# A change to a kernel

A Trainium2 kernel in raw Bass. Each change is traced through the code before it is run; then its result is given, and at the end why.

## The inputs

The reference program's inputs, by name, type and shape:

~~~text
L0_attn_x: float32 [8, 256, 128]
L0_attn_Wqa: float32 [128, 64]
L0_attn_Wqb: float32 [64, 128]
L0_attn_Wkva: float32 [128, 32]
L0_attn_Wkvb: float32 [32, 64]
L0_attn_Wout: float32 [128, 128]
L0_attn_bout: float32 [128]
L0_ffn_wqkv: float32 [2, 128, 1536]
L0_ffn_q_scale: float32 [2, 64]
L0_ffn_k_scale: float32 [2, 64]
L0_ffn_wo: float32 [2, 512, 128]
L0_ffn_ln_g: float32 [2, 128]
L0_ffn_ln_b: float32 [2, 128]
L0_ffn_w1: float32 [2, 128, 682]
L0_ffn_b1: float32 [2, 682]
L0_ffn_w2: float32 [2, 341, 128]
L0_ffn_b2: float32 [2, 128]
~~~

## The kernel

This version passes the check below. Parts that the changes do not touch are left out, as marked.

~~~python
import numpy as np
import concourse.bass as bass
from concourse import mybir
from contextlib import ExitStack
FP32 = mybir.dt.float32
BF16 = mybir.dt.bfloat16
ALU = mybir.AluOpType
ACT = mybir.ActivationFunctionType
AX = mybir.AxisListType
PARTS = 128
BATCH, SEQ, DIM = 8, 256, 128
TILES = SEQ // PARTS
# ... lines 13 to 16 left out
A_QK = A_HEADS + A_KV
A_SCALE = A_D ** -0.5
SPLIT = 3
A_STACK = SPLIT * SPLIT * A_D
DEPTH, HEADS, HD = 2, 8, 64
WINDOW = 64
INNER = HEADS * HD
PAIRS = HEADS // 2
QK_SCALE = 8.0
HID = int(DIM * 4 * 2 / 3)
HCH = [(c, min(PARTS, HID - c)) for c in range(0, HID, PARTS)]
# ... lines 28 to 33 left out
C_ID = 0
C_MA = C_ID + PARTS
# ... lines 36 to 41 left out
def shape_constants():
# ... lines 43 to 49 left out
    q1, k1 = q + PARTS, np.arange(B1K)[None, :] + WINDOW
# ... lines 51 to 64 left out
    scale = base[None, :] ** ((t - f(SEQ // 2)) / f(WINDOW // 2))[:, None]
# ... lines 66 to 71 left out
ONE = 1
class Own:
    def __init__(self, eng, sem, per):
        self.eng, self.sem, self.per, self.n, self.base = eng, sem, per, 0, 0
    def begin(self, index):
        self.base, self.n = index * self.per, 0
    def end(self):
        assert self.n == self.per, (self.sem.name, self.n, self.per)
# ... lines 80 to 83 left out
def build_program(nc, a, out):
    ctx = ExitStack()
    with ctx:
        def sb(name, shape, dt=FP32):
            return ctx.enter_context(nc.sbuf_tensor(name, shape, dt))
# ... lines 89 to 93 left out
        ident = const[:, C_ID:C_MA]
# ... lines 95 to 103 left out
        x_all = sb("x_all", [PARTS, BATCH, TILES, DIM])
        xT = sb("xT", [PARTS, BATCH, SEQ])
# ... lines 106 to 120 left out
        xnT = sb("xnT", [PARTS, SEQ])
# ... lines 122 to 127 left out
        qkT_a = sb("qkT_a", [A_STACK, A_QK, SEQ], BF16)
        p_a = sb("p_a", [PARTS, A_HEADS, PARTS + SEQ])
# ... lines 130 to 133 left out
        pT_a = sb("pT_a", [PARTS, 4, PARTS + SEQ])
        o_a = sb("o_a", [PARTS, TILES, DIM])
        oT_a = sb("oT_a", [PARTS, SEQ])
# ... lines 137 to 142 left out
        wqkv = sb("wqkv", [PARTS, 3 * INNER])
        wo = sb("wo", [PARTS, PAIRS, DIM])
        scales = sb("scales", [PARTS, 2, HD])
        tab_c = sb("tab_c", [PARTS, TILES, 2, HD])
        tab_s = sb("tab_s", [PARTS, TILES, 2, HD])
        hT = sb("hT", [PARTS, SEQ])
# ... lines 149 to 166 stand in the diff
        w2 = sb("w2", [PARTS, NCH, DIM])
        b1 = sb("b1", [PARTS, 2, NCH])
        b2 = sb("b2", [PARTS, 1])
        ln_g = sb("ln_g", [PARTS, 1])
        ln_b = sb("ln_b", [PARTS, 1])
        hTf = sb("hTf", [PARTS, 2, SEQ])
# ... lines 173 to 190 left out
        def S(name):
            if name not in names:
                names[name] = sem(name)
            return names[name]
# ... lines 195 to 200 left out
        USES_A = [(0, 0, 8), (1, 0, 4), (1, 4, 4), (0, 8, 8), (1, 8, 4), (1, 12, 4)]
# ... lines 202 to 207 left out
        def p_slice_a(qt, h):
            return p_a[:, h, 0:PARTS] if qt == 0 else p_a[:, h, PARTS:PARTS + SEQ]
        USES_B = [(0, (0, 2, 4, 6)), (0, (1, 3, 5, 7)), (1, (0, 2)), (1, (1, 3)), (1, (4, 6)), (1, (5, 7))]
        NUB = len(USES_B)
        sc_b = [full(2), full(3), full(4)]
        pj = bank[0]
        pt_b = [full(5), full(6)]
# ... lines 215 to 222 stand in the diff
        @block.sync
        def _(e):
            e.dma_start(const[:, :], a["consts"]).then_inc(ld_c, 16)
            e.dma_start(x_all[:, 0, :, :], a["L0_attn_x"][0].rearrange("(t p) d -> p t d", p=PARTS)).then_inc(ld_x0, 16)
            e.dma_start(wqa[:, :], a["L0_attn_Wqa"]).then_inc(ld_w, 16)
# ... lines 228 to 232 left out
            e.dma_start(x_all[:, 1:BATCH, :, :],
                        a["L0_attn_x"][1:BATCH].rearrange("b (t p) d -> p b t d", p=PARTS)).then_inc(ld_x, 16)
            with e.Fori(0, DEPTH) as l:
                e.wait_ge(S("b_y"), ONE + l * BATCH)
                plain(e)
                one = bass.ds(l, 1)
                e.dma_start(wqkv[:, :], a["L0_ffn_wqkv"][one, :, :].rearrange("o p n -> p (o n)")).then_inc(ld_att, 16)
                e.dma_start(wo[:, :, :], a["L0_ffn_wo"][one, :, :].rearrange("o (c p) n -> p (o c) n", p=PARTS)).then_inc(ld_att, 16)
                e.dma_start(scales[:, 0, :], a["L0_ffn_q_scale"][one, :].broadcast_to([PARTS, HD])).then_inc(ld_att, 16)
                e.dma_start(scales[:, 1, :], a["L0_ffn_k_scale"][one, :].broadcast_to([PARTS, HD])).then_inc(ld_att, 16)
                e.wait_ge(S("f_x"), ONE + l * GROUPS)
                plain(e)
                e.dma_start(w1[:, :], a["L0_ffn_w1"][one, :, :].rearrange("o p n -> p (o n)")).then_inc(ld_ffn, 16)
                w2l = a["L0_ffn_w2"][one, :, :]
                b1l = a["L0_ffn_b1"][one, :]
                for c, (h0, n) in enumerate(HCH):
                    e.dma_start(w2[0:n, c, :], w2l[:, h0:h0 + n, :].rearrange("o p n -> (o p) n")).then_inc(ld_ffn, 16)
                    for half in range(2):
                        col = half * HID + h0
                        e.dma_start(b1[0:n, half, c:c + 1], b1l[:, col:col + n].rearrange("o p -> p o")).then_inc(ld_ffn, 16)
                e.dma_start(b2[:, :], a["L0_ffn_b2"][one, :].rearrange("o p -> p o")).then_inc(ld_ffn, 16)
                e.dma_start(ln_g[:, :], a["L0_ffn_ln_g"][one, :].rearrange("o p -> p o")).then_inc(ld_ffn, 16)
                e.dma_start(ln_b[:, :], a["L0_ffn_ln_b"][one, :].rearrange("o p -> p o")).then_inc(ld_ffn, 16)
            with e.Fori(0, GROUPS) as g:
# ... lines 257 to 262 left out
        def _(t):
            for name in ("a_xnT a_qkv a_st a_sc a_pT a_pv a_oT a_y a_h0T b_qk b_vp b_trT b_sc b_pT b_pv b_y f_h f_ty f_up "
# ... lines 265 to 268 left out
            t.transpose(full(0)[0:A_QL, 0:PARTS], wqa[:, :], ident)
            t.transpose(full(0)[0:A_KVL, PARTS:2 * PARTS], wkva[:, :], ident).then_inc(S("w_t"), 1)
# ... lines 271 to 274 left out
            def a_norm_t(b, first=False):
                t.wait_ge(S("a_xn"), ONE + b + 1)
                if not first:
                    t.wait_ge(S("a_h0T_out"), ONE + b - 1)
                for n in range(TILES):
                    m = t.transpose(misc_a[:, n * PARTS:(n + 1) * PARTS], xn[:, n, :], ident)
# ... lines 281 to 287 left out
            def a_stack_t(b):
                t.wait_ge(S("a_stack"), ONE + b + 1)
                k = 0
                for n in range(TILES):
                    for h0 in range(0, A_QK, 8):
                        hs = min(8, A_QK - h0)
# ... lines 294 to 298 left out
                        dst = pt_a[k % 2].bitcast(BF16)
# ... lines 300 to 304 left out
            def a_scores(b, u):
                qt, h0, nh = USES_A[u]
# ... lines 307 to 310 left out
                dst = sc_a[u % 2]
                per = 512 // keys_a(qt)
                mask = mask_a0 if qt == 0 else mask_a1
                for half in range(2):
                    m = t.matmul(dst[:, half * 512:half * 512 + 512], ident_h[:, :],
                                 mask[:, :, :].rearrange("p a b -> p (a b)") if qt == 0 else
                                 mask[:, :, :, :].rearrange("p a c b -> p (a c b)"), start=True, stop=False,
                                 skip_group_check=True)
                    for i in range(per):
                        h = h0 + half * per + i
                        c = half * 512 + i * keys_a(qt)
                        m = t.matmul(dst[:, c:c + keys_a(qt)], qkT_a[:, h, qt * PARTS:(qt + 1) * PARTS],
                                     qkT_a[:, A_HEADS + h // A_GROUP, 0:keys_a(qt)], start=False, stop=True,
                                     skip_group_check=True)
                m.then_inc(S("a_sc"), 1)
            def a_turn_p(b, h):
# ... lines 327 to 335 left out
                dst = pt_a[h % 2]
# ... lines 337 to 339 left out
            def a_values(b, h):
# ... lines 341 to 346 left out
                for qt in range(TILES):
                    for kb in range(qt + 1):
                        blk = qt + kb
                        m = t.matmul(ov_a[:, qt * DIM + h * A_D:qt * DIM + (h + 1) * A_D],
                                     pT_a[:, h % 4, blk * PARTS:(blk + 1) * PARTS],
                                     v_a[:, kb, kv * A_D:(kv + 1) * A_D], start=(kb == 0), stop=(kb == qt))
                m.then_inc(S("a_pv"), 1)
            def a_out(b, more):
                t.wait_ge(S("a_o"), ONE + b + 1)
                if more:
# ... lines 357 to 359 left out
                for n in range(TILES):
                    m = t.transpose(misc_a[:, n * PARTS:(n + 1) * PARTS], o_a[:, n, :], ident)
# ... lines 362 to 367 left out
            def a_h0(b):
                t.wait_ge(S("a_h0"), ONE + b + 1)
                for n in range(TILES):
                    m = t.transpose(misc_a[:, n * PARTS:(n + 1) * PARTS], z_a[:, n, :], ident)
                m.then_inc(S("a_h0T"), 1)
            def a_body(b, more):
                a_scores(b, 0)
                a_scores(b, 1)
                if more:
# ... lines 377 to 379 left out
                if more:
# ... lines 381 to 394 left out
                if more:
                    a_stack_t(b + 1)
                a_out(b, more)
                a_h0(b)
            t.wait_ge(S("w_ready"), 2)
            a_norm_t(0, first=True)
            a_proj(0)
            a_stack_t(0)
            with t.Fori(0, BATCH - 1) as b:
                a_body(b, True)
            a_body(BATCH - 1, False)
            def b_proj(i, n):
                if n == 0:
                    t.wait_ge(S("b_hT"), ONE + 2 * i + 2)
                    t.wait_ge(S("b_trT_out"), ONE + 4 * i)
                else:
                    t.wait_ge(S("b_rot"), ONE + 2 * i + 1)
                for c in range(2):
                    m = t.matmul(pj[:, c * INNER:(c + 1) * INNER], hT[:, n * PARTS:(n + 1) * PARTS],
                                 wqkv[:, c * INNER:(c + 1) * INNER], start=True, stop=True)
                m.then_inc(S("b_qk"), 1)
            def b_v(i):
                t.wait_ge(S("b_rot"), ONE + 2 * i + 2)
                for n in range(TILES):
# ... lines 419 to 462 stand in the diff
                    t.wait_ge(S("b_x"), ONE + i)
                if p == 2:
                    t.wait_ge(S("b_o"), ONE + 2 * i + 1)
                for kb in range(2):
                    q0 = kb * PARTS
                    for k in range(2):
# ... lines 469 to 475 stand in the diff
                t.wait_ge(S("b_o"), ONE + 2 * i + 2)
# ... lines 477 to 502 stand in the diff
                for n in range(GT):
                    m = t.transpose(lnf[0][:, n * PARTS:(n + 1) * PARTS], hTf[:, n // TILES, (n % TILES) * PARTS:(n % TILES + 1) * PARTS], ident)
                m.then_inc(S("f_h"), 1)
            def f_back_t(i):
                t.wait_ge(S("f_y"), ONE + i + 1)
                t.wait_ge(S("f_yT"), ONE + i)
                for n in range(GT):
                    m = t.transpose(lnf[1][:, n * PARTS:(n + 1) * PARTS], yf[:, n, :], ident)
                m.then_inc(S("f_ty"), 1)
            def f_up(i, c):
                if c == 0:
                    t.wait_ge(S("f_yT"), ONE + i + 1)
                h0, n = HCH[c]
# ... lines 516 to 520 left out
                for half in range(2):
                    col = (1 - half) * HID + h0
                    m = t.matmul(up[half][c % 2][0:n, :], w1[:, col:col + n], yfT[:, :], start=True, stop=True)
                    m.then_inc(S("f_up"), 1)
            def f_down(i, c):
                h0, n = HCH[c]
# ... lines 527 to 532 left out
            def f_body(i, more):
                f_up(i, 0)
                f_up(i, 1)
                if more:
# ... lines 537 to 541 left out
                if more:
                    f_back_t(i + 1)
            with t.Fori(0, DEPTH) as l:
                i0 = l * BATCH
                t.wait_ge(ld_att, l * 64 + 64)
                t.wait_ge(S("a_h0T_out"), ONE + BATCH)
                t.wait_ge(S("f_x"), ONE + l * GROUPS)
# ... lines 549 to 558 stand in the diff
                f_norm_t(g0)
                f_back_t(g0)
                with t.Fori(0, GROUPS - 1) as g:
                    f_body(g0 + g, True)
                f_body(g0 + (GROUPS - 1), False)
            t.wait_ge(S("f_x"), ONE + DEPTH * GROUPS)
            for g in range(GROUPS):
                for n in range(GT):
                    m = t.transpose(full(g)[:, n * PARTS:(n + 1) * PARTS],
                                    xT[:, 2 * g + n // TILES, (n % TILES) * PARTS:(n % TILES + 1) * PARTS], ident)
                m.then_inc(S("last_t"), 1)
        @block.scalar
        def _(s):
            for name in ("a_xnT_out a_st_out a_exp a_pT_act a_oT_out a_h0T_out b_hT b_sq b_v b_trT_out b_exp b_pT_act b_o "
# ... lines 573 to 575 left out
            s.activation(wqaT[:, :], full(0)[0:A_QL, 0:PARTS], ACT.Copy).then_inc(S("w_copied"), 1)
            s.activation(wkvaT[:, :], full(0)[0:A_KVL, PARTS:2 * PARTS], ACT.Copy).then_inc(S("w_copied"), 1)
            s.wait_ge(S("w_prod"), 1)
            s.activation(w_a[:, 0:DIM], full(1)[:, 0:DIM], ACT.Copy).then_inc(S("w_ready"), 1)
            s.activation(w_a[:, DIM:A_W].rearrange("p (c x) -> p c x", c=2),
                         full(1)[:, DIM:A_W].rearrange("p (x c) -> p c x", c=2), ACT.Copy).then_inc(S("w_ready"), 1)
            def a_xnT(b):
                s.wait_ge(S("a_xnT"), ONE + b + 1)
                s.wait_ge(S("a_qkv"), ONE + b)
                s.activation(xnT[:, :], misc_a[:, 0:SEQ], ACT.Copy).then_inc(S("a_xnT_out"), 1)
            def a_stack_out(b):
                k = 0
                for n in range(TILES):
                    for h0 in range(0, A_QK, 8):
                        hs = min(8, A_QK - h0)
# ... lines 591 to 593 left out
                        src = pt_a[k % 2].bitcast(BF16)[0:A_STACK, 0:hs * PARTS].rearrange("p (h q) -> p h q", h=hs)
                        s.activation(qkT_a[:, h0:h0 + hs, n * PARTS:(n + 1) * PARTS], src, ACT.Copy)\
                            .then_inc(S("a_st_out"), 1)
                        k += 1
            def a_exp(b, u):
                qt, h0, nh = USES_A[u]
# ... lines 600 to 603 left out
                nk = keys_a(qt)
                for i in range(nh):
                    m = s.activation(p_slice_a(qt, h0 + i), sc_a[u % 2][:, i * nk:(i + 1) * nk], ACT.Exp,
                                     bias=nm_a[:, qt, h0 + i:h0 + i + 1], scale=A_SCALE,
                                     accum_out=sum_a[:, qt, h0 + i:h0 + i + 1])
                m.then_inc(S("a_exp"), 1)
            def a_pT_out(b, h):
# ... lines 611 to 613 left out
                s.activation(pT_a[:, h % 4, :], pt_a[h % 2][:, 0:PARTS + SEQ], ACT.Copy).then_inc(S("a_pT_act"), 1)
            def a_tail(b):
                s.wait_ge(S("a_oT"), ONE + b + 1)
                s.activation(oT_a[:, :], misc_a[:, 0:SEQ], ACT.Copy).then_inc(S("a_oT_out"), 1)
                s.wait_ge(S("a_h0T"), ONE + b + 1)
                s.activation(xT[:, bass.ds(b, 1), :].rearrange("p o s -> p (o s)"), misc_a[:, 0:SEQ], ACT.Copy)\
                    .then_inc(S("a_h0T_out"), 1)
            def a_body(b, more):
                a_exp(b, 0)
                a_exp(b, 1)
                if more:
# ... lines 625 to 635 left out
                if more:
# ... lines 637 to 640 left out
            with s.Fori(0, BATCH - 1) as b:
                a_body(b, True)
            a_body(BATCH - 1, False)
            def b_hT(i, b):
                s.wait_ge(S("b_vp"), ONE + 2 * i)
                src = xT[:, bass.ds(b, 1), :].rearrange("p o s -> p (o s)")
                s.activation(hT[0:64, :], src[0:64, :], ACT.Copy).then_inc(S("b_hT"), 1)
                s.activation(hT[64:128, 1:SEQ], src[64:128, 0:SEQ - 1], ACT.Copy).then_inc(S("b_hT"), 1)
            def b_sq(i, n):
# ... lines 650 to 679 stand in the diff
                if h >= 4:
                    s.wait_ge(S("b_pv"), ONE + i * PAIRS + h // 2 - 1)
                s.activation(pT_b[:, h % 4, :], pt_b[h % 2][:, 0:PARTS + SEQ], ACT.Copy).then_inc(S("b_pT_act"), 1)
            def b_o(i, k):
                s.wait_ge(S("b_pv"), ONE + i * PAIRS + 2 * k + 2)
# ... lines 685 to 712 stand in the diff
                for n in range(2):
                    s.activation(hTf[0:64, n, :], src[0:64, n, :], ACT.Copy).then_inc(S("f_hT"), 1)
                    s.activation(hTf[64:128, n, 1:SEQ], src[64:128, n, 0:SEQ - 1], ACT.Copy).then_inc(S("f_hT"), 1)
            def f_yT(i):
                s.wait_ge(S("f_ty"), ONE + i + 1)
                s.wait_ge(S("f_up"), ONE + i * (2 * NCH))
                s.activation(yfT[:, :], lnf[1], ACT.Identity, bias=ln_b[:, 0:1], scale=ln_g[:, 0:1])\
                    .then_inc(S("f_yT"), 1)
            def f_gate(i, c):
                h0, n = HCH[c]
                s.wait_ge(S("f_up"), ONE + i * (2 * NCH) + 2 * c + 1)
                s.wait_ge(S("f_act"), ONE + i * NCH)
                s.activation(gate[0:n, c, :], up[0][c % 2][0:n, :], ACT.Gelu, bias=b1[0:n, 1, c:c + 1])\
                    .then_inc(S("f_gate"), 1)
            def f_body(i, g, more):
                if more:
# ... lines 729 to 731 left out
                if more:
                    f_yT(i + 1)
            with s.Fori(0, DEPTH) as l:
                i0 = l * BATCH
                s.wait_ge(S("b_zero"), 2)
                s.wait_ge(S("f_x"), ONE + l * GROUPS)
                s.wait_ge(S("a_h0T_out"), ONE + BATCH)
# ... lines 739 to 749 stand in the diff
                f_hT(g0, 0)
                f_yT(g0)
                with s.Fori(0, GROUPS - 1) as g:
                    f_body(g0 + g, g, True)
                f_body(g0 + (GROUPS - 1), GROUPS - 1, False)
        @block.vector
        def _(v):
            for name in ("a_ve a_xn a_rope a_nm a_pT_dve a_o a_ve2 a_h0 b_tab b_ss b_n2 b_rot b_r8 b_scq b_mx b_nm b_inv "
                         "b_p b_pT_dve b_x f_st f_mv f_ve f_y f_act f_x").split():
# ... lines 759 to 765 stand in the diff
            v.tensor_copy(ident_h[:, :], ident)
            v.tensor_copy(mask_a0[:, :, :], const[:, C_MA:C_MB0].unsqueeze(1).broadcast_to([PARTS, 4, PARTS]))
            v.tensor_copy(mask_a1[:, :, 1, :], const[:, C_MA:C_MB0].unsqueeze(1).broadcast_to([PARTS, 2, PARTS]))
            v.tensor_copy(mask_b0[:, :, :], const[:, C_MB0:C_MB1].unsqueeze(1).broadcast_to([PARTS, 4, PARTS]))
# ... lines 770 to 776 left out
            def a_stats(b, x_loaded):
# ... lines 778 to 780 left out
                src = x_all[:, bass.ds(b, 1), :, :].rearrange("p o t d -> p (o t) d")
                for n in range(TILES):
                    m = v.bn_stats(st[:, n, :], src[:, n, :])
# ... lines 784 to 789 left out
            def a_norm(b):
                src = x_all[:, bass.ds(b, 1), :, :].rearrange("p o t d -> p (o t) d")
                v.wait_ge(S("a_rs"), ONE + b + 1)
                v.wait_ge(S("a_xnT"), ONE + b)
                for n in range(TILES):
                    m = v.tensor_scalar(xn[:, n, :], src[:, n, :], mv[:, n, 0:1], rs1[:, n:n + 1],
                                        ALU.subtract, ALU.mult)
                m.then_inc(S("a_xn"), 1)
            def a_rope(b):
# ... lines 799 to 804 left out
                v.tensor_tensor(rope_c[:, :, :, :], qk, bcast_heads(cos_a, TILES, A_QK, A_D), ALU.mult)
                for k in range(2):
                    v.tensor_tensor(rope_s[:, :, :, k::2], qk[:, :, :, 1 - k::2],
                                    bcast_heads(sin_a[:, :, k::2], TILES, A_QK, A_D // 2), ALU.mult)
                v.tensor_copy(v_new[:, :, :], qkv[:, :, w:A_W]).then_inc(S("a_rope"), 1)
            def a_max(b, u):
                qt, h0, nh = USES_A[u]
# ... lines 812 to 814 left out
                nk = keys_a(qt)
                own_s.step(v.tensor_reduce(mx_a[:, qt, h0:h0 + nh], sc_a[u % 2][:, :].rearrange("p (h k) -> p h k", k=nk),
                                           AX.X, ALU.max))
                v.tensor_scalar(nm_a[:, qt, h0:h0 + nh], mx_a[:, qt, h0:h0 + nh], -A_SCALE, None, ALU.mult)\
                    .then_inc(S("a_nm"), 1)
            def a_pT_out(b, h):
# ... lines 821 to 823 left out
                v.tensor_copy(pT_a[:, h % 4, :], pt_a[h % 2][:, 0:PARTS + SEQ]).then_inc(S("a_pT_dve"), 1)
            def a_o(b):
                v.wait_ge(S("a_exp"), ONE + b * NUA + NUA)
                own_s.step(v.reciprocal(inv_a[:, :, :], sum_a[:, :, :]))
# ... lines 828 to 833 left out
            def a_tail(b):
# ... lines 835 to 838 left out
                for k in range(2):
                    src = y_a if k == 0 else z_a
# ... lines 841 to 858 left out
                    else:
                        for n in range(TILES):
                            m = v.tensor_scalar(z_a[:, n, :], z_a[:, n, :], mv2[:, n, 0:1], rs2[:, n:n + 1],
                                                ALU.subtract, ALU.mult)
                        m.then_inc(S("a_h0"), 1)
                own_t.end()
            def a_body(b, more):
                own_s.begin(b)
                a_max(b, 0)
                if more:
                    a_stats(b + 1, ld_x)
                a_max(b, 1)
                if more:
# ... lines 872 to 874 left out
                if more:
# ... lines 876 to 890 left out
            with v.Fori(0, BATCH - 1) as b:
                a_body(b, True)
            a_body(BATCH - 1, False)
            def l_tables(l):
                v.wait_ge(ld_att, l * 64 + 64)
                v.wait_ge(S("b_rot"), ONE + l * (BATCH * TILES))
                for n in range(TILES):
                    v.tensor_tensor(tab_c[:, n, :, :], rot_raw[:, 0, n, :, :], scales[:, :, :], ALU.mult)
                    for k in range(2):
                        o = slice(k * (HD // 2), (k + 1) * (HD // 2))
                        p = slice((1 - k) * (HD // 2), (2 - k) * (HD // 2))
                        m = v.tensor_tensor(tab_s[:, n, :, o], rot_raw[:, 1, n, :, o], scales[:, :, p], ALU.mult)
                m.then_inc(S("b_tab"), 1)
                v.wait_ge(S("b_tab"), ONE + l + 1)
            def b_norms(i, n):
                v.wait_ge(S("b_sq"), ONE + 2 * i + n + 1)
                v.wait_ge(S("b_r"), ONE + 2 * i)
                v.tensor_reduce(ss[:, n, :], sq[:, :, :].rearrange("p c (h d) -> p (c h) d", d=HD), AX.X, ALU.add)\
                    .then_inc(S("b_ss"), 1)
                v.wait_ge(S("b_ss"), ONE + 2 * i + n + 1)
                v.tensor_scalar(ss[:, n, :], ss[:, n, :], TINY, None, ALU.max).then_inc(S("b_n2"), 1)
            def b_rot(i, n):
                v.wait_ge(S("b_trT"), ONE + 4 * i)
                v.wait_ge(S("b_qkr"), ONE + 2 * i)
                src = pj[:, :].rearrange("p (c h d) -> p c h d", c=2, d=HD)
                v.tensor_tensor(rc[:, n, :, :].rearrange("p c (h d) -> p c h d", d=HD), src,
                                tab_c[:, n, :, :].unsqueeze(2).broadcast_to([PARTS, 2, HEADS, HD]), ALU.mult)
                dst = rs[:, n, :, :].rearrange("p c (h d) -> p c h d", d=HD)
                for k in range(2):
                    o = slice(k * (HD // 2), (k + 1) * (HD // 2))
                    p = slice((1 - k) * (HD // 2), (2 - k) * (HD // 2))
# ... lines 922 to 954 stand in the diff
                    v.wait_ge(S("b_pv"), ONE + i * PAIRS + h // 2 - 1)
                v.tensor_copy(pT_b[:, h % 4, :], pt_b[h % 2][:, 0:PARTS + SEQ]).then_inc(S("b_pT_dve"), 1)
            def b_x(i, b):
# ... lines 958 to 986 stand in the diff
                    m = v.bn_stats(stf[:, n, :], lnf[0][:, n * PARTS:(n + 1) * PARTS])
                m.then_inc(S("f_st"), 1)
                v.wait_ge(S("f_st"), ONE + i + 1)
                plain(v)
# ... lines 991 to 995 left out
            def f_norm(i):
                v.wait_ge(S("f_rs"), ONE + i + 1)
                v.wait_ge(S("f_ty"), ONE + i)
                for n in range(GT):
                    m = v.tensor_scalar(yf[:, n, :], lnf[0][:, n * PARTS:(n + 1) * PARTS], mvf[:, n, 0:1],
                                        rsf[:, n:n + 1], ALU.subtract, ALU.mult)
                m.then_inc(S("f_y"), 1)
            def f_act(i, c):
                h0, n = HCH[c]
# ... lines 1005 to 1007 left out
                v.scalar_tensor_tensor(out=act[0:n, c, :], in0=up[1][c % 2][0:n, :], scalar=b1[0:n, 0, c:c + 1],
                                       in1=gate[0:n, c, :], op0=ALU.add, op1=ALU.mult).then_inc(S("f_act"), 1)
# ... lines 1010 to 1014 left out
            def f_body(i, g, more):
                f_act(i, 0)
                f_act(i, 1)
                if more:
                    f_stats(i + 1)
                f_act(i, 2)
                if more:
                    f_norm(i + 1)
                f_x(i, g)
# ... lines 1024 to 1036 stand in the diff
                f_norm(g0)
                with v.Fori(0, GROUPS - 1) as g:
                    f_body(g0 + g, g, True)
                f_body(g0 + (GROUPS - 1), GROUPS - 1, False)
            for g in range(GROUPS):
# ... lines 1042 to 1054 left out
            for g in range(GROUPS):
                for n in range(GT):
                    m = v.tensor_scalar(xl[:, g, n, :], full(g)[:, n * PARTS:(n + 1) * PARTS], mvl[:, g, n, 0:1],
                                        rsl[:, g * GT + n:g * GT + n + 1], ALU.subtract, ALU.mult)
# ... lines 1059 to 1064 left out
        def _(g):
            for name in ("a_rs a_sum a_stack a_v a_rs2 b_r b_add b_qkr f_rs").split():
# ... lines 1067 to 1071 left out
            def a_split(b):
# ... lines 1073 to 1079 left out
                for i in range(SPLIT):
                    for n in range(TILES):
                        for h0, h1, dst in ((0, A_HEADS, stack[:, n, 0:A_HEADS, i, :, :]),
                                            (A_HEADS, A_QK, stack[:, n, A_HEADS:A_QK, :, i, :])):
                            m = g.tensor_copy(dst, rest[:, n, h0:h1, :].unsqueeze(2)
                                              .broadcast_to([PARTS, h1 - h0, SPLIT, A_D]))
# ... lines 1086 to 1114 left out
            def b_norm(i, n):
                g.wait_ge(S("b_n2"), ONE + 2 * i + n + 1)
                g.wait_ge(S("b_r8"), ONE + i)
                g.tensor_tensor(r_qk[:, n, :], ss[:, n, :], minus_half[:, :], ALU.pow).then_inc(S("b_r"), 1)
                g.wait_ge(S("b_rot"), ONE + 2 * i + n + 1)
                g.tensor_tensor(rc[:, n, :, :], rc[:, n, :, :], rs[:, n, :, :], ALU.add).then_inc(S("b_add"), 1)
                g.wait_ge(S("b_add"), ONE + 2 * i + n + 1)
                k = rc[:, n, 1, :].rearrange("p (h d) -> p h d", d=HD)
                g.tensor_tensor(k, k, r_qk[:, n, HEADS:2 * HEADS].unsqueeze(2).broadcast_to([PARTS, HEADS, HD]),
                                ALU.mult).then_inc(S("b_qkr"), 1)
# ... lines 1125 to 1155 left out
~~~

## The check

Each version is built for the chip and then run in the instruction-level simulator with its race detector on. The run must end, and the outputs must be finite and agree with the reference within bounds. A version can fail by a data race, a semaphore race, a deadlock, NaN or inf, wrong values, a read of memory that it has not written, or a refusal by the build. The simulator fills memory that was never written with NaN and refuses most reads of bytes that still belong to an earlier tile.

## Change 1, to the kernel above

~~~diff
--- before.py
+++ after.py
@@ -149,18 +149,17 @@
         sq = sb("sq", [PARTS, 2, INNER])
         ss = sb("ss", [PARTS, TILES, 2 * HEADS])
         r_qk = sb("r_qk", [PARTS, TILES, 2 * HEADS])
-        r_q8 = sb("r_q8", [PARTS, TILES, HEADS])
+        r_q8 = [sb(f"r_q8{i}", [PARTS, TILES, HEADS]) for i in range(2)]
         rc = sb("rc", [PARTS, TILES, 2, INNER])
         rs = sb("rs", [PARTS, TILES, 2, INNER])
-        qkT = sb("qkT", [PARTS, 2, PAIRS, SEQ])
-        v_b = sb("v_b", [PARTS, TILES, INNER])
-        p_b0 = sb("p_b0", [PARTS, HEADS, PARTS])
-        p_b1 = sb("p_b1", [PARTS, HEADS, SEQ])
-        mx_b = sb("mx_b", [PARTS, TILES, HEADS])
-        nm_b = sb("nm_b", [PARTS, TILES, HEADS])
-        scq_b = sb("scq_b", [PARTS, TILES, HEADS])
-        sum_b = sb("sum_b", [PARTS, TILES, HEADS])
-        inv_b = sb("inv_b", [PARTS, TILES, HEADS])
+        qkT = [sb(f"qkT{i}", [PARTS, 2, PAIRS, SEQ]) for i in range(2)]
+        v_b = [sb(f"v_b{i}", [PARTS, TILES, INNER]) for i in range(2)]
+        p_b0 = [sb(f"p_b0{i}", [PARTS, HEADS, PARTS]) for i in range(2)]
+        p_b1 = [sb(f"p_b1{i}", [PARTS, HEADS, SEQ]) for i in range(2)]
+        mx_b = [sb(f"mx_b{i}", [PARTS, TILES, HEADS]) for i in range(2)]
+        nm_b = [sb(f"nm_b{i}", [PARTS, TILES, HEADS]) for i in range(2)]
+        sum_b = [sb(f"sum_b{i}", [PARTS, TILES, HEADS]) for i in range(2)]
+        inv_b = [sb(f"inv_b{i}", [PARTS, TILES, HEADS]) for i in range(2)]
         pT_b = sb("pT_b", [PARTS, 4, PARTS + SEQ])
         oT_b = sb("oT_b", [PARTS, PAIRS, SEQ])
         w1 = sb("w1", [PARTS, 2 * HID])
@@ -215,8 +214,10 @@
         ov_b = full(7)
         def keys_b(qt):
             return PARTS if qt == 0 else B1K
-        def p_slice_b(qt, h):
-            return p_b0[:, h, :] if qt == 0 else p_b1[:, h, WINDOW:SEQ]
+        def p_slice_b(par, qt, h):
+            return p_b0[par][:, h, :] if qt == 0 else p_b1[par][:, h, WINDOW:SEQ]
+        def done(x, per, first):
+            return per * x if first else per * (x - 1)
         lnf = [full(0), full(1)]
         up = [[full(2), full(3)], [full(4), full(5)]]
         down = full(6)
@@ -419,44 +420,45 @@
                     m = t.matmul(pj[:, n * INNER:(n + 1) * INNER], hT[:, n * PARTS:(n + 1) * PARTS],
                                  wqkv[:, 2 * INNER:3 * INNER], start=True, stop=True)
                     m.then_inc(S("b_vp"), 1)
-            def b_turn_qk(i):
-                for n in range(TILES):
-                    t.wait_ge(S("b_qkr"), ONE + 2 * i + n + 1)
-                    for c in range(2):
-                        if n == 0:
-                            t.wait_ge(S("b_v"), ONE + 2 * i + c + 1)
-                        else:
-                            t.wait_ge(S("b_trT_out"), ONE + 4 * i + c + 1)
-                        for p in range(PAIRS):
-                            m = t.transpose(pj[:, c * 512 + p * PARTS:c * 512 + (p + 1) * PARTS],
-                                            rc[:, n, c, p * PARTS:(p + 1) * PARTS], ident)
-                        m.then_inc(S("b_trT"), 1)
-            def b_scores(i, u):
+            def b_turn_qk(i, n):
+                t.wait_ge(S("b_qkr"), ONE + 2 * i + n + 1)
+                for c in range(2):
+                    if n == 0:
+                        t.wait_ge(S("b_v"), ONE + 2 * i + c + 1)
+                    else:
+                        t.wait_ge(S("b_trT_out"), ONE + 4 * i + c + 1)
+                    for p in range(PAIRS):
+                        m = t.transpose(pj[:, c * 512 + p * PARTS:c * 512 + (p + 1) * PARTS],
+                                        rc[:, n, c, p * PARTS:(p + 1) * PARTS], ident)
+                    m.then_inc(S("b_trT"), 1)
+            def b_scores(x, par, u):
                 qt, heads = USES_B[u]
                 nk = keys_b(qt)
                 if u == 0:
-                    t.wait_ge(S("b_trT_out"), ONE + 4 * i + 4)
-                t.wait_ge(S("b_exp"), ONE + i * NUB + u - 2) if u >= 2 else t.wait_ge(S("b_exp"), ONE + i * NUB)
+                    t.wait_ge(S("b_trT_out"), ONE + 4 * x + 4)
+                t.wait_ge(S("b_exp"), ONE + x * NUB + (u - 2 if u >= 2 else 0))
                 dst = sc_b[u % 3]
                 mask = mask_b0[:, :, :] if qt == 0 else mask_b1[:, :, :]
+                k0, k1 = (0, PARTS) if qt == 0 else (WINDOW, SEQ)
                 t.matmul(dst[:, 0:len(heads) * nk], ident_h[:, :], mask.rearrange("p a b -> p (a b)"),
                          start=True, stop=False, skip_group_check=True)
                 for n, h in enumerate(heads):
                     r = (h % 2) * HD
-                    m = t.matmul(dst[:, n * nk:(n + 1) * nk], qkT[r:r + HD, 0, h // 2, qt * PARTS:(qt + 1) * PARTS],
-                                 qkT[r:r + HD, 1, h // 2, SEQ * 0 + (0 if qt == 0 else WINDOW):(PARTS if qt == 0 else SEQ)],
-                                 start=False, stop=True, skip_group_check=True)
+                    m = t.matmul(dst[:, n * nk:(n + 1) * nk],
+                                 qkT[par][r:r + HD, 0, h // 2, qt * PARTS:(qt + 1) * PARTS],
+                                 qkT[par][r:r + HD, 1, h // 2, k0:k1], start=False, stop=True,
+                                 skip_group_check=True)
                 m.then_inc(S("b_sc"), 1)
-            def b_turn_p(i, h):
+            def b_turn_p(i, par, h):
                 t.wait_ge(S("b_p"), ONE + i * HEADS + h + 1)
-                name = "b_pT_act" if h % 2 == 0 else "b_pT_dve"
-                t.wait_ge(S(name), ONE + i * (HEADS // 2) + h // 2)
+                t.wait_ge(S("b_pT_act" if h % 2 == 0 else "b_pT_dve"), ONE + i * (HEADS // 2) + h // 2)
                 dst = pt_b[h % 2]
-                t.transpose(dst[:, 0:PARTS], p_b0[:, h, :], ident)
+                t.transpose(dst[:, 0:PARTS], p_b0[par][:, h, :], ident)
                 for kb in range(2):
-                    m = t.transpose(dst[:, (kb + 1) * PARTS:(kb + 2) * PARTS], p_b1[:, h, kb * PARTS:(kb + 1) * PARTS], ident)
+                    m = t.transpose(dst[:, (kb + 1) * PARTS:(kb + 2) * PARTS],
+                                    p_b1[par][:, h, kb * PARTS:(kb + 1) * PARTS], ident)
                 m.then_inc(S("b_pT"), 1)
-            def b_values(i, p):
+            def b_values(i, par, p):
                 t.wait_ge(S("b_pT_act"), ONE + i * (HEADS // 2) + p + 1)
                 t.wait_ge(S("b_pT_dve"), ONE + i * (HEADS // 2) + p + 1)
                 if p == 0:
@@ -469,7 +471,7 @@
                         h = 2 * p + k
                         src = pT_b[:, h % 4, 0:SEQ] if kb == 0 else pT_b[:, h % 4, SEQ:SEQ + PARTS]
                         m = t.matmul(ov_b[k * HD:(k + 1) * HD, (p % 2) * SEQ + q0:(p % 2) * SEQ + SEQ],
-                                     v_b[:, kb, h * HD:(h + 1) * HD], src, start=(kb == 0), stop=(kb == 1),
+                                     v_b[par][:, kb, h * HD:(h + 1) * HD], src, start=(kb == 0), stop=(kb == 1),
                                      skip_group_check=True)
                 m.then_inc(S("b_pv"), 1)
             def b_out(i):
@@ -477,26 +479,43 @@
                 for p in range(PAIRS):
                     m = t.matmul(ov_b[:, 0:SEQ], wo[:, p, :], oT_b[:, p, :], start=(p == 0), stop=(p == PAIRS - 1))
                 m.then_inc(S("b_y"), 1)
-            def b_body(i, more):
-                b_scores(i, 0)
-                b_scores(i, 1)
-                b_scores(i, 2)
-                if more:
-                    b_proj(i + 1, 0)
-                b_scores(i, 3)
-                b_scores(i, 4)
-                if more:
-                    b_proj(i + 1, 1)
-                b_scores(i, 5)
-                for h in range(HEADS):
-                    b_turn_p(i, h)
-                    if h % 2 == 0 and h:
-                        b_values(i, h // 2 - 1)
-                b_values(i, PAIRS - 1)
-                if more:
+            def b_step(i, par, one, two):
+                nxt = 1 - par
+                if one:
                     b_v(i + 1)
-                    b_turn_qk(i + 1)
+                b_turn_p(i, par, 0)
+                b_turn_p(i, par, 1)
+                if one:
+                    b_turn_qk(i + 1, 0)
+                b_values(i, par, 0)
+                b_turn_p(i, par, 2)
+                b_turn_p(i, par, 3)
+                if one:
+                    b_turn_qk(i + 1, 1)
+                b_values(i, par, 1)
+                if one:
+                    b_scores(i + 1, nxt, 0)
+                if two:
+                    b_proj(i + 2, 0)
+                if one:
+                    b_scores(i + 1, nxt, 1)
+                b_turn_p(i, par, 4)
+                b_turn_p(i, par, 5)
+                if one:
+                    b_scores(i + 1, nxt, 2)
+                b_values(i, par, 2)
+                b_turn_p(i, par, 6)
+                b_turn_p(i, par, 7)
+                if one:
+                    b_scores(i + 1, nxt, 3)
+                b_values(i, par, 3)
+                if two:
+                    b_proj(i + 2, 1)
+                if one:
+                    b_scores(i + 1, nxt, 4)
                 b_out(i)
+                if one:
+                    b_scores(i + 1, nxt, 5)
             def f_norm_t(i):
                 t.wait_ge(S("f_hT"), ONE + 4 * i + 4)
                 t.wait_ge(S("f_y"), ONE + i)
@@ -549,10 +568,17 @@
                 b_proj(i0, 0)
                 b_proj(i0, 1)
                 b_v(i0)
-                b_turn_qk(i0)
-                with t.Fori(0, BATCH - 1) as b:
-                    b_body(i0 + b, True)
-                b_body(i0 + (BATCH - 1), False)
+                b_turn_qk(i0, 0)
+                b_turn_qk(i0, 1)
+                b_proj(i0 + 1, 0)
+                b_proj(i0 + 1, 1)
+                for u in range(NUB):
+                    b_scores(i0, 0, u)
+                with t.Fori(0, (BATCH - 2) // 2) as j:
+                    b_step(i0 + 2 * j, 0, True, True)
+                    b_step(i0 + 2 * j + 1, 1, True, True)
+                b_step(i0 + (BATCH - 2), 0, True, False)
+                b_step(i0 + (BATCH - 1), 1, False, False)
                 g0 = l * GROUPS
                 t.wait_ge(ld_ffn, (l + 1) * (16 * FFN_LOADS))
                 t.wait_ge(S("b_x"), ONE + i0 + BATCH)
@@ -650,30 +676,31 @@
                 s.wait_ge(S("b_qk"), ONE + 2 * i + n + 1)
                 s.wait_ge(S("b_ss"), ONE + 2 * i + n)
                 s.activation(sq[:, :, :].rearrange("p c n -> p (c n)"), pj[:, :], ACT.Square).then_inc(S("b_sq"), 1)
-            def b_v(i):
+            def b_v(x, par, first=False):
                 for n in range(TILES):
-                    s.wait_ge(S("b_vp"), ONE + 2 * i + n + 1)
-                    s.wait_ge(S("b_pv"), ONE + i * PAIRS)
-                    s.activation(v_b[:, n, :], pj[:, n * INNER:(n + 1) * INNER], ACT.Copy).then_inc(S("b_v"), 1)
-            def b_qkT(i):
-                for n in range(TILES):
-                    for c in range(2):
-                        s.wait_ge(S("b_trT"), ONE + 4 * i + 2 * n + c + 1)
-                        s.wait_ge(S("b_sc"), ONE + i * NUB)
-                        s.activation(qkT[:, c, :, n * PARTS:(n + 1) * PARTS],
-                                     pj[:, c * 512:(c + 1) * 512].rearrange("p (a q) -> p a q", a=PAIRS),
-                                     ACT.Copy).then_inc(S("b_trT_out"), 1)
-            def b_exp(i, u):
+                    s.wait_ge(S("b_vp"), ONE + 2 * x + n + 1)
+                    if n == 0:
+                        s.wait_ge(S("b_pv"), ONE + done(x, PAIRS, first))
+                    s.activation(v_b[par][:, n, :], pj[:, n * INNER:(n + 1) * INNER], ACT.Copy).then_inc(S("b_v"), 1)
+            def b_qkT(x, par, n, first=False):
+                for c in range(2):
+                    s.wait_ge(S("b_trT"), ONE + 4 * x + 2 * n + c + 1)
+                    if n == 0 and c == 0:
+                        s.wait_ge(S("b_sc"), ONE + done(x, NUB, first))
+                    s.activation(qkT[par][:, c, :, n * PARTS:(n + 1) * PARTS],
+                                 pj[:, c * 512:(c + 1) * 512].rearrange("p (a q) -> p a q", a=PAIRS),
+                                 ACT.Copy).then_inc(S("b_trT_out"), 1)
+            def b_exp(x, par, u, first=False):
                 qt, heads = USES_B[u]
-                s.wait_ge(S("b_sc"), ONE + i * NUB + u + 1)
-                s.wait_ge(S("b_nm"), ONE + i * NUB + u + 1)
+                s.wait_ge(S("b_sc"), ONE + x * NUB + u + 1)
+                s.wait_ge(S("b_nm"), ONE + x * NUB + u + 1)
                 if u == 0:
-                    s.wait_ge(S("b_pT"), ONE + i * HEADS)
+                    s.wait_ge(S("b_pT"), ONE + done(x, HEADS, first))
                 nk = keys_b(qt)
                 for n, h in enumerate(heads):
-                    m = s.activation(p_slice_b(qt, h), sc_b[u % 3][:, n * nk:(n + 1) * nk], ACT.Exp,
-                                     bias=nm_b[:, qt, h:h + 1], scale=scq_b[:, qt, h:h + 1],
-                                     accum_out=sum_b[:, qt, h:h + 1])
+                    m = s.activation(p_slice_b(par, qt, h), sc_b[u % 3][:, n * nk:(n + 1) * nk], ACT.Exp,
+                                     bias=nm_b[par][:, qt, h:h + 1], scale=r_q8[par][:, qt, h:h + 1],
+                                     accum_out=sum_b[par][:, qt, h:h + 1])
                 m.then_inc(S("b_exp"), 1)
             def b_pT_out(i, h):
                 s.wait_ge(S("b_pT"), ONE + i * HEADS + h + 1)
@@ -685,28 +712,36 @@
                 s.wait_ge(S("b_y"), ONE + i)
                 s.activation(oT_b[:, 2 * k:2 * k + 2, :], ov_b[:, :].rearrange("p (a q) -> p a q", a=2), ACT.Copy)\
                     .then_inc(S("b_o"), 1)
-            def b_body(i, b, more):
-                if more:
-                    b_hT(i + 1, b + 1)
-                b_exp(i, 0)
-                b_exp(i, 1)
-                b_exp(i, 2)
-                if more:
-                    b_sq(i + 1, 0)
-                b_exp(i, 3)
-                b_exp(i, 4)
-                if more:
-                    b_sq(i + 1, 1)
-                b_exp(i, 5)
+            def b_step(i, b, par, one, two):
+                nxt = 1 - par
+                if one:
+                    b_v(i + 1, nxt)
                 b_pT_out(i, 0)
+                if one:
+                    b_qkT(i + 1, nxt, 0)
                 b_pT_out(i, 2)
+                if one:
+                    b_qkT(i + 1, nxt, 1)
+                if two:
+                    b_hT(i + 2, b + 2)
+                if one:
+                    b_exp(i + 1, nxt, 0)
+                if two:
+                    b_sq(i + 2, 0)
                 b_pT_out(i, 4)
                 b_o(i, 0)
+                if one:
+                    b_exp(i + 1, nxt, 1)
                 b_pT_out(i, 6)
+                if one:
+                    b_exp(i + 1, nxt, 2)
+                    b_exp(i + 1, nxt, 3)
                 b_o(i, 1)
-                if more:
-                    b_v(i + 1)
-                    b_qkT(i + 1)
+                if two:
+                    b_sq(i + 2, 1)
+                if one:
+                    b_exp(i + 1, nxt, 4)
+                    b_exp(i + 1, nxt, 5)
             def f_hT(i, g):
                 s.wait_ge(S("f_h"), ONE + i)
                 src = xT[:, bass.ds(g * 2, 2), :]
@@ -739,11 +774,19 @@
                 b_hT(i0, 0)
                 b_sq(i0, 0)
                 b_sq(i0, 1)
-                b_v(i0)
-                b_qkT(i0)
-                with s.Fori(0, BATCH - 1) as b:
-                    b_body(i0 + b, b, True)
-                b_body(i0 + (BATCH - 1), BATCH - 1, False)
+                b_v(i0, 0, first=True)
+                b_qkT(i0, 0, 0, first=True)
+                b_qkT(i0, 0, 1, first=True)
+                b_hT(i0 + 1, 1)
+                b_sq(i0 + 1, 0)
+                b_sq(i0 + 1, 1)
+                for u in range(NUB):
+                    b_exp(i0, 0, u, first=True)
+                with s.Fori(0, (BATCH - 2) // 2) as j:
+                    b_step(i0 + 2 * j, 2 * j, 0, True, True)
+                    b_step(i0 + 2 * j + 1, 2 * j + 1, 1, True, True)
+                b_step(i0 + (BATCH - 2), BATCH - 2, 0, True, False)
+                b_step(i0 + (BATCH - 1), BATCH - 1, 1, False, False)
                 g0 = l * GROUPS
                 s.wait_ge(ld_ffn, (l + 1) * (16 * FFN_LOADS))
                 s.wait_ge(S("b_x"), ONE + i0 + BATCH)
@@ -759,7 +802,9 @@
                 v.sem_inc(S(name), ONE)
             v.memset(minus_half[:, :], -0.5).then_inc(S("half"), 1)
             v.memset(hT[64:128, 0:1], 0.0).then_inc(S("b_zero"), 1)
-            v.memset(p_b1[:, :, 0:WINDOW], 0.0).then_inc(S("b_zero"), 1)
+            for par in range(2):
+                m = v.memset(p_b1[par][:, :, 0:WINDOW], 0.0)
+            m.then_inc(S("b_zero"), 1)
             v.memset(hTf[64:128, :, 0:1], 0.0).then_inc(S("f_zero"), 1)
             v.memset(mask_a1[:, :, 0, :], 0.0)
             v.wait_ge(ld_c, 16)
@@ -922,33 +967,32 @@
                     m = v.tensor_tensor(dst[:, :, :, o], src[:, :, :, p],
                                         tab_s[:, n, :, o].unsqueeze(2).broadcast_to([PARTS, 2, HEADS, HD // 2]), ALU.mult)
                 m.then_inc(S("b_rot"), 1)
-            def b_r8(i):
-                v.wait_ge(S("b_r"), ONE + 2 * i + 2)
-                v.tensor_scalar(r_q8[:, :, :], r_qk[:, :, 0:HEADS], QK_SCALE, None, ALU.mult).then_inc(S("b_r8"), 1)
-            def b_scq(i):
-                v.wait_ge(S("b_r8"), ONE + i + 1)
-                v.wait_ge(S("b_exp"), ONE + i * NUB)
-                v.tensor_copy(scq_b[:, :, :], r_q8[:, :, :]).then_inc(S("b_scq"), 1)
-                v.wait_ge(S("b_scq"), ONE + i + 1)
-            def b_max(i, u):
+            def b_r8(x, par, first=False):
+                v.wait_ge(S("b_r"), ONE + 2 * x + 2)
+                v.wait_ge(S("b_exp"), ONE + done(x, NUB, first))
+                v.tensor_scalar(r_q8[par][:, :, :], r_qk[:, :, 0:HEADS], QK_SCALE, None, ALU.mult)\
+                    .then_inc(S("b_r8"), 1)
+            def b_max(x, par, u):
                 qt, heads = USES_B[u]
                 nk = keys_b(qt)
-                v.wait_ge(S("b_sc"), ONE + i * NUB + u + 1)
+                v.wait_ge(S("b_sc"), ONE + x * NUB + u + 1)
                 hs = slice(heads[0], heads[-1] + 1, 2)
-                v.tensor_reduce(mx_b[:, qt, hs], sc_b[u % 3][:, 0:len(heads) * nk].rearrange("p (h k) -> p h k", k=nk),
+                v.tensor_reduce(mx_b[par][:, qt, hs],
+                                sc_b[u % 3][:, 0:len(heads) * nk].rearrange("p (h k) -> p h k", k=nk),
                                 AX.X, ALU.max).then_inc(S("b_mx"), 1)
-                v.wait_ge(S("b_mx"), ONE + i * NUB + u + 1)
-                v.scalar_tensor_tensor(out=nm_b[:, qt, hs], in0=mx_b[:, qt, hs], scalar=-1.0, in1=scq_b[:, qt, hs],
-                                       op0=ALU.mult, op1=ALU.mult).then_inc(S("b_nm"), 1)
-            def b_probs(i, heads, k):
+                v.wait_ge(S("b_mx"), ONE + x * NUB + u + 1)
+                v.scalar_tensor_tensor(out=nm_b[par][:, qt, hs], in0=mx_b[par][:, qt, hs], scalar=-1.0,
+                                       in1=r_q8[par][:, qt, hs], op0=ALU.mult, op1=ALU.mult).then_inc(S("b_nm"), 1)
+            def b_probs(i, par, k):
                 v.wait_ge(S("b_exp"), ONE + i * NUB + (4 if k == 0 else 6))
-                h0 = heads[0]
-                v.reciprocal(inv_b[:, :, h0:h0 + 4], sum_b[:, :, h0:h0 + 4]).then_inc(S("b_inv"), 1)
+                h0 = 4 * k
+                v.reciprocal(inv_b[par][:, :, h0:h0 + 4], sum_b[par][:, :, h0:h0 + 4]).then_inc(S("b_inv"), 1)
                 v.wait_ge(S("b_inv"), ONE + 2 * i + k + 1)
-                for h in heads:
-                    v.tensor_scalar(p_slice_b(0, h), p_slice_b(0, h), inv_b[:, 0, h:h + 1], None, ALU.mult)
-                    v.tensor_scalar(p_slice_b(1, h), p_slice_b(1, h), inv_b[:, 1, h:h + 1], None, ALU.mult)\
-                        .then_inc(S("b_p"), 1)
+                for h in range(h0, h0 + 4):
+                    for qt in range(2):
+                        m = v.tensor_scalar(p_slice_b(par, qt, h), p_slice_b(par, qt, h),
+                                            inv_b[par][:, qt, h:h + 1], None, ALU.mult)
+                    m.then_inc(S("b_p"), 1)
             def b_pT_out(i, h):
                 v.wait_ge(S("b_pT"), ONE + i * HEADS + h + 1)
                 if h >= 4:
@@ -958,29 +1002,33 @@
                 v.wait_ge(S("b_y"), ONE + i + 1)
                 x = xT[:, bass.ds(b, 1), :].rearrange("p o s -> p (o s)")
                 v.tensor_tensor(x, ov_b[:, 0:SEQ], x, ALU.add).then_inc(S("b_x"), 1)
-            def b_body(i, b, more):
-                b_scq(i)
-                b_max(i, 0)
-                b_max(i, 1)
-                b_max(i, 2)
-                b_max(i, 3)
-                if more:
-                    b_norms(i + 1, 0)
-                    b_rot(i + 1, 0)
-                b_max(i, 4)
-                b_max(i, 5)
-                b_probs(i, (0, 1, 2, 3), 0)
-                if more:
-                    b_norms(i + 1, 1)
-                    b_rot(i + 1, 1)
+            def b_step(i, b, par, one, two):
+                nxt = 1 - par
+                b_probs(i, par, 0)
                 b_pT_out(i, 1)
-                b_probs(i, (4, 5, 6, 7), 1)
+                b_probs(i, par, 1)
                 b_pT_out(i, 3)
+                if one:
+                    b_max(i + 1, nxt, 0)
+                if two:
+                    b_norms(i + 2, 0)
+                    b_rot(i + 2, 0)
                 b_pT_out(i, 5)
+                if one:
+                    b_max(i + 1, nxt, 1)
+                    b_max(i + 1, nxt, 2)
                 b_pT_out(i, 7)
-                if more:
-                    b_r8(i + 1)
+                if one:
+                    b_max(i + 1, nxt, 3)
+                if two:
+                    b_norms(i + 2, 1)
+                    b_rot(i + 2, 1)
+                if one:
+                    b_max(i + 1, nxt, 4)
+                    b_max(i + 1, nxt, 5)
                 b_x(i, b)
+                if two:
+                    b_r8(i + 2, par)
             def f_stats(i):
                 v.wait_ge(S("f_h"), ONE + i + 1)
                 for n in range(GT):
@@ -1024,13 +1072,18 @@
             with v.Fori(0, DEPTH) as l:
                 i0 = l * BATCH
                 l_tables(l)
-                for n in range(TILES):
-                    b_norms(i0, n)
-                    b_rot(i0, n)
-                b_r8(i0)
-                with v.Fori(0, BATCH - 1) as b:
-                    b_body(i0 + b, b, True)
-                b_body(i0 + (BATCH - 1), BATCH - 1, False)
+                for x, par in ((i0, 0), (i0 + 1, 1)):
+                    for n in range(TILES):
+                        b_norms(x, n)
+                        b_rot(x, n)
+                    b_r8(x, par, first=True)
+                for u in range(NUB):
+                    b_max(i0, 0, u)
+                with v.Fori(0, (BATCH - 2) // 2) as j:
+                    b_step(i0 + 2 * j, 2 * j, 0, True, True)
+                    b_step(i0 + 2 * j + 1, 2 * j + 1, 1, True, True)
+                b_step(i0 + (BATCH - 2), BATCH - 2, 0, True, False)
+                b_step(i0 + (BATCH - 1), BATCH - 1, 1, False, False)
                 g0 = l * GROUPS
                 v.wait_ge(ld_ffn, (l + 1) * (16 * FFN_LOADS))
                 f_stats(g0)
~~~

### Trace

1. Hunks in the diff's order.
   - Buffers: `r_q8`, `qkT`, `v_b`, `p_b0`, `p_b1`, `mx_b`, `nm_b`, `sum_b`, `inv_b` become lists of two, and `scq_b` is removed.
   - Helpers: `p_slice_b` takes `par`, and `done(x, per, first)` is new.
   - Tensor: `b_turn_qk` is split per `n`. `b_scores`, `b_turn_p` and `b_values` take `par`. `b_body` becomes `b_step`, which interleaves blocks i, i+1 and i+2 over `pj`, `sc_b`, `pt_b` and `ov_b`. The prologue does projection, turning and scores for i0 and projection for i0+1, then 3 trips of two steps and two tail steps.
   - Scalar: `b_v`, `b_qkT` and `b_exp` wait through `done` on `b_pv`, `b_sc` and `b_pT`. The prologue adds i0+1 and six exps of i0.
   - Vector: two memsets of `p_b1` share one `b_zero` increment. `b_scq` is gone. `b_r8` gets a `b_exp` wait. `b_max` reads `r_q8[par]`. The prologue handles i0 and i0+1, then the six maxima.

2. Space. Per partition, `qkT` adds 2*4*256*4 = 8192 bytes, `v_b` 4096, `p_b0` 4096, `p_b1` 8192, and the statistics a few hundred, less 64 for `scq_b`. That is near 24 KiB. Many buffer lines are left out, so no total can be formed here.

3. Does the `b_zero` count still hold? `hT` gives 1 and the last of the two `p_b1` memsets gives 1, so `s.wait_ge(S("b_zero"), 2)` is met. The memset of `p_b1[0]` carries no increment. The exps write only columns WINDOW and up, so they do not touch its bytes. The transposes read those bytes after `b_p`, which the Vector engine increments from much later instructions, on the queue the Trainium skill calls strict FIFO. Nothing here blocks.

4. `done` in numbers, with `return per * x if first else per * (x - 1)`:
   - For x = 0, first: 0.
   - For x = 1, first: per * 1.
   - For x = 2, not first: per * 1, which is block 0 complete. That is the right guard for parity 0.
   - For x = 1, the parity-1 buffer was last used by block x-2 of the previous layer. The not-first form, per * 0, would describe that.
   - So `first=True` at x = i0+1 asks for block i0 complete. It matters which calls do this.

5. Callers with `first=True`. On Scalar these are `b_v(i0, 0, first=True)`, two `b_qkT(i0, 0, ...)` and `b_exp(i0, 0, u, first=True)`. All have x = i0, where per * i0 means every earlier block is finished. On layer 0 the thresholds are ONE + 0 = 1, met by the initial increments of ONE. On layer 1, i0 = 8, so `b_pv` >= 1+32, `b_sc` >= 1+48 and `b_pT` >= 1+64. These are the exact totals of layer 0: 8*4, 8*6 and 8*8. They close.

6. On Vector, the loop is `for x, par in ((i0, 0), (i0 + 1, 1)):` with `b_r8(x, par, first=True)` in its body. Does the second trip ask for something not yet possible? Layer 0, x = 1: `v.wait_ge(S("b_exp"), ONE + done(x, NUB, first))` gives 1 + 6*1 = 7. `b_exp` starts at 1 and gains 1 per `b_exp` use, so 7 needs all six exps of block 0.

7. Who produces those six? Scalar reaches `b_exp(0, 0, 0, first=True)`, whose waits are:
   - `b_sc` >= 1+0+0+1 = 2;
   - `s.wait_ge(S("b_nm"), ONE + x * NUB + u + 1)`, which is `b_nm` >= 2;
   - `b_pT` >= 1.

   `b_nm` is incremented in the attention block only by `b_max`, in its `scalar_tensor_tensor`. On Vector, `for u in range(NUB): b_max(i0, 0, u)` stands after the loop over x. The call `b_max(0, 0, 0)` is therefore behind the wait on `b_exp` >= 7 in the same instruction stream.

8. Could anything else raise `b_exp` or `b_nm`? The start list adds ONE once: `b_exp` is in Scalar's name list and `b_nm` in Vector's. The `a_` section uses the separate names `a_exp` and `a_nm`. Other engines' printed blocks only wait on `b_exp`. Even if `b_r` and `b_sc` arrive, the cycle remains: Vector at `b_exp` >= 7, Scalar at `b_nm` >= 2.

9. Does execution reach that point?
   - Vector for x = 0: `b_norms` waits `b_sq` 2 and 3, from Scalar's `b_sq(0, n)`. `b_rot` waits `b_trT` >= 1 and `b_qkr` >= 1. `b_r8(0)` waits `b_r` >= 3 and `b_exp` >= 1, which are satisfiable.
   - Tensor then runs `b_proj(0,0)`, `b_proj(0,1)`, `b_v(0)` and both `b_turn_qk(0, n)`. Scalar's `b_v` and `b_qkT` follow, so `b_trT` reaches 5.
   - For x = 1: `b_hT(1, 1)` waits `b_vp` >= 3, which is met. `b_proj(1, 0)` waits `b_hT` >= 5 and `b_trT_out` >= 5, which are met. `b_sq(1, n)` and `b_norms(1, n)` run. `b_rot(1, n)` needs `b_trT` >= 5 and `b_qkr` >= 3, met from block 0.
   - GpSimd's `b_norm(1, n)` waits `b_r8` >= 2, met by `b_r8(0)`. Its calling loop is left out, but whichever way it goes Vector cannot get past `b_r8(1)`.

10. Tensor meanwhile issues `b_scores(0, 0, u)`. Uses u = 0, 1, 2 wait `b_exp` >= 1 and go to the three `sc_b` regions. Use u = 3 waits `ONE + 0 + 1` = 2 and stops. With Scalar at its first exp, all three engines stand still.

11. Is a race met before that? In the prologue, `pj` is rewritten for `b_proj(1, 0)` after `b_trT_out` >= 5, which covers the last read of the turned block. `b_proj(1, 1)` waits `b_rot` >= 4, after the Vector reads of `pj`. `sq` for block 1 waits `b_ss`. `rc` is rewritten after `b_trT` >= 5. `hT` is rewritten by `b_hT(1, 1)` after `b_vp` >= 3, which follows the last matmul reading it. `qkT[0]` is read only after `b_trT_out` >= 5. These places are ordered.

12. Operand legality. `b_exp` takes `scale=r_q8[par][:, qt, h:h + 1]`, a [P, 1] SBUF operand, as `scq_b` was. It is ordered through `b_nm`, which follows `b_r8` on Vector. The list-indexed tensors keep their old shapes, and no new dtype or PSUM write form appears.

13. Weighing. The circular wait depends on no timing: Vector waits for block 0's exps inside `b_r8(1, 1, first=True)`, and those exps wait for block 0's maxima, issued later by Vector. It is met in layer 0, before any steady step. The unseen space total is the only thing that could come earlier, and it is merely possible. The forecast is a hang.

Verdict before the run: it deadlocks (chance of passing: 2 in 100).

### Result

The version deadlocked.

~~~text
DeadlockException: Deadlock detected!
simulate(): machine quiescent with 16 timeline(s) still parked — deadlock:
  Core 0: ACT waits for DVE, DVE waits for ACT.
  The program has branches, so an instruction said to be still to come may never run.
  Core 0: ACT is stuck at I-4116 (FusedRegOps, just before kernel.py:701): b_nm (Sem169) is 1 and must be >= 2. DVE I-3161 (TensorScalarPtr, kernel.py:984) would add 1, but comes 3 instructions after I-3155, where DVE is stuck; 23 more instructions would add to it.
  Core 0: DVE is stuck at I-3155 (TensorScalarPtr, kernel.py:973): b_exp (Sem153) is 1 and must be >= 7. ACT I-2092 (Activation, kernel.py:701) would add 1, but comes 4 instructions after I-4116, where ACT is stuck; 23 more instructions would add to it.
  Core 0: PE is stuck at I-899 (Matmult, kernel.py:443): b_exp (Sem153) is 1 and must be >= 2. ACT I-2092 (Activation, kernel.py:701) would add 1, but comes 4 instructions after I-4116, where ACT is stuck; 23 more instructions would add to it.
  Core 0: SP is stuck at I-71 (EventSemaphore, just before kernel.py:240): b_y (Sem107) is 1 and must be >= 9. PE I-1122 (Matmult, kernel.py:480) would add 1, but co
~~~

## Trying a fix

Steps 6 and 7 found it: DVE waits for `b_exp` >= 7 in `b_r8(1, 1, first=True)`, ACT for `b_nm` >= 2. The repair must make x = i0+1 wait only for the previous layer's exps, as step 4's not-first form does; x = i0 keeps `first=True`.

~~~diff
--- before.py
+++ after.py
@@ -1077,5 +1077,5 @@
                         b_norms(x, n)
                         b_rot(x, n)
-                    b_r8(x, par, first=True)
+                    b_r8(x, par, first=(par == 0))
                 for u in range(NUB):
                     b_max(i0, 0, u)
~~~

For x = i0+1 the threshold becomes ONE + 6 * i0: 1 in layer 0 and 49 in layer 1, both reached before this call. It still covers block i0-1, the last user of the parity-1 `r_q8` and `nm_b`. Vector then reaches the six maxima. The steady steps, never yet run, may hide an order fault, as may the left-out GpSimd calls; the printed waits followed through one step close, so a pass is likely. Chance of passing: 88 in 100.

The patched version passed the check.

The run confirms that the prologue no longer blocks and that the steady steps, untried until then, end with outputs in bounds; the patched version was not run on a chip. The patch cures the fault and gives up no overlap and no part of the change. Moving the second `b_r8` call behind the six `b_max(i0, 0, u)` calls should also break the cycle, but would wait for more than the buffer needs; that was not run.

## Why change 1 failed

A stream cannot pass a wait whose increments depend on its own later instructions. Before the change, `b_r8` had no wait on `b_exp`, and `b_scq(i)` asked only for the exps of blocks before i. The Trainium skill, on debugging hangs, names unsatisfiable semaphore waits as a cause, so a chip would hang too (not run).

The trace in hindsight. The forecast was right. Step 6 decided it and step 7 closed the cycle; step 10's Tensor stop matches the message. Step 2 left the space total open because buffer lines are left out; the program was built and simulated, which settles that for this build. Step 9 rested partly on GpSimd's left-out calling loop; DVE reaching the wait for 7 confirms that its inputs arrived. Step 3 leaned on "strict FIFO" for the unsignalled memset. Queue order alone is not data visibility, and the failing run does not test that step, though the patched version passed with the same memsets.

To carry over. When a software pipeline gains a second prologue block, compute each buffer-reuse wait for that block separately, and check that the increments it demands do not depend on instructions issued later in the same engine's stream.
